# Source histogram: sharing the one-hot lane rows between the Vector and Scalar engines

A Trainium2 kernel in raw Bass, reviewed for correctness before it was run.

## The reference

~~~python
import numpy as np
import jax
import jax.numpy as jnp
def _softmax(x, axis=-1):
    return jax.nn.softmax(x, axis=axis)
def _gelu(x):
    return jax.nn.gelu(x, approximate=True)
def _silu(x):
    return jax.nn.silu(x)
def _sigmoid(x):
    return jax.nn.sigmoid(x)
def _layernorm(x, axis=-1, eps=1e-05):
    m = jnp.mean(x, axis=axis, keepdims=True)
    v = jnp.var(x, axis=axis, keepdims=True)
    return (x - m) / jnp.sqrt(v + eps)
def _scatter_add(tgt, idx, src, axis=0):
    return tgt.at[idx].add(src)
def _segment_sum(src, seg, n):
    return jax.ops.segment_sum(src, seg, n)
kernel_name = 'mk_gnn_resnorm_d4_gnn_r32_eb3e30'
def setup_inputs(seed: int=0):
    np.random.seed(seed)
    _w = jnp.asarray
    def _rec_inputs():
        import jax
        import jax.numpy as jnp
        _gk = jax.random.key(seed)
        x = -0.0005121 + 1.001 * jax.random.normal(jax.random.fold_in(_gk, 1), (3125, 64), jnp.float32)
        _s = jax.random.randint(jax.random.fold_in(_gk, 2), (50000,), 0, 3125, jnp.int32)
        _d = jax.random.randint(jax.random.fold_in(_gk, 3), (50000,), 0, 3125, jnp.int32)
        _loop = jnp.arange(3125, dtype=jnp.int32)
        src = jnp.concatenate([_s, _d, _loop])
        dst = jnp.concatenate([_d, _s, _loop])
        _o = jnp.argsort(dst, stable=True)
        src = src[_o]
        dst = dst[_o]
        edge_attr_16 = -0.00010739 + 0.99994 * jax.random.normal(jax.random.fold_in(_gk, 13), (103125, 16), jnp.float32)
        edge_attr_32 = -5.16925e-05 + 1.00005 * jax.random.normal(jax.random.fold_in(_gk, 14), (103125, 32), jnp.float32)
        edge_weight1 = jax.random.uniform(jax.random.fold_in(_gk, 16), (103125, 1), jnp.float32, 0.0, 0.999999)
        return (x, src, dst, edge_attr_16, edge_attr_32, edge_weight1)
    x, src, dst, edge_attr_16, edge_attr_32, edge_weight1 = _rec_inputs()
    def _L0_gnn_setup():
        import jax, jax.numpy as jnp
        import numpy as np
        N, D, E, DE, DG, H, DOUT = (50000, 64, 25000, 16, 64, 256, 64)
        def mish(x):
            return x * jnp.tanh(jax.nn.softplus(x))
        key = jax.random.key(seed)
        ks = jax.random.split(key, 8)
        return {'nodes': jax.random.normal(ks[0], (N, D), dtype=jnp.float32), 'edges': jax.random.normal(ks[1], (E, DE), dtype=jnp.float32), 'globals_': jax.random.normal(ks[2], (1, DG), dtype=jnp.float32), 'senders': jax.random.randint(ks[3], (E,), 0, N, dtype=jnp.int32), 'receivers': jax.random.randint(ks[4], (E,), 0, N, dtype=jnp.int32), 'We_kernel': jax.random.normal(ks[5], (DE, D), dtype=jnp.float32) * (1.0 / np.sqrt(DE)), 'We_bias': jnp.zeros((D,), dtype=jnp.float32), 'epsilon': jnp.zeros((1, 1), dtype=jnp.float32), 'W1': jax.random.normal(ks[6], (D + DG, H), dtype=jnp.float32) * (1.0 / np.sqrt(D + DG)), 'b1': jnp.zeros((H,), dtype=jnp.float32), 'W2': jax.random.normal(ks[7], (H, DOUT), dtype=jnp.float32) * (1.0 / np.sqrt(H)), 'b2': jnp.zeros((DOUT,), dtype=jnp.float32)}
    _L0_gnn_all = _L0_gnn_setup()
    _L0_gnn_in = {k: v for k, v in _L0_gnn_all.items() if k in ('globals_', 'We_kernel', 'We_bias', 'epsilon', 'W1', 'b1', 'W2', 'b2')}
    del _L0_gnn_all
    def _L1_gnn_setup():
        import jax, jax.numpy as jnp
        import numpy as np
        N_NODES = 3125
        N_EDGES = 100000
        EDGE_OUT = 32
        HID = 128
        NODE_OUT = 64
        N_GRAPHS = 16
        key = jax.random.key(seed)
        ks = jax.random.split(key, 9)
        x = jax.random.normal(ks[0], (N_NODES, 64), dtype=jnp.float32)
        edge_index = jax.random.randint(ks[1], (2, N_EDGES), 0, N_NODES, dtype=jnp.int64)
        edge_attr = jax.random.normal(ks[2], (N_EDGES, EDGE_OUT), dtype=jnp.float32)
        u = jax.random.normal(ks[3], (N_GRAPHS, 1), dtype=jnp.float32)
        batch = jnp.sort(jax.random.randint(ks[4], (N_NODES,), 0, N_GRAPHS, dtype=jnp.int64))
        d_in = 3 * EDGE_OUT + 1
        W1 = jax.random.normal(ks[5], (d_in, HID), dtype=jnp.float32) / np.sqrt(d_in)
        b1 = jnp.zeros((HID,), dtype=jnp.float32)
        W2 = jax.random.normal(ks[6], (HID, NODE_OUT), dtype=jnp.float32) / np.sqrt(HID)
        b2 = jnp.zeros((NODE_OUT,), dtype=jnp.float32)
        return {'x': x, 'edge_index': edge_index, 'edge_attr': edge_attr, 'u': u, 'batch': batch, 'W1': W1, 'b1': b1, 'W2': W2, 'b2': b2}
    _L1_gnn_all = _L1_gnn_setup()
    _L1_gnn_in = {k: v for k, v in _L1_gnn_all.items() if k in ('u', 'W1', 'b1', 'W2', 'b2')}
    del _L1_gnn_all
    def _L2_gnn_setup():
        import math
        import jax, jax.numpy as jnp
        import numpy as np
        N_NODES = 50000
        N_EDGES = 18750
        IN_CH = 64
        HEADS = 2
        C = 64
        HC = HEADS * C
        EDGE_DIM = 32
        def _layernorm(x, g, b, eps=1e-05):
            m = jnp.mean(x, axis=-1, keepdims=True)
            v = jnp.mean(jnp.square(x - m), axis=-1, keepdims=True)
            return (x - m) / jnp.sqrt(v + eps) * g + b
        key = jax.random.key(seed)
        ks = jax.random.split(key, 12)
        s = 0.05
        return {'x': jax.random.normal(ks[0], (N_NODES, IN_CH), jnp.float32), 'edge_index': jax.random.randint(ks[1], (2, N_EDGES), 0, N_NODES, dtype=jnp.int64), 'edge_attr': jax.random.normal(ks[2], (N_EDGES, EDGE_DIM), jnp.float32), 'Wq': s * jax.random.normal(ks[3], (IN_CH, HC), jnp.float32), 'bq': jnp.zeros((HC,), jnp.float32), 'Wk': s * jax.random.normal(ks[4], (IN_CH, HC), jnp.float32), 'bk': jnp.zeros((HC,), jnp.float32), 'Wv': s * jax.random.normal(ks[5], (IN_CH, HC), jnp.float32), 'bv': jnp.zeros((HC,), jnp.float32), 'We': s * jax.random.normal(ks[6], (EDGE_DIM, HC), jnp.float32), 'Wp': s * jax.random.normal(ks[7], (HC, IN_CH), jnp.float32), 'bp': jnp.zeros((IN_CH,), jnp.float32), 'ln1_g': jnp.ones((IN_CH,), jnp.float32), 'ln1_b': jnp.zeros((IN_CH,), jnp.float32), 'ln2_g': jnp.ones((IN_CH,), jnp.float32), 'ln2_b': jnp.zeros((IN_CH,), jnp.float32), 'W1': s * jax.random.normal(ks[8], (IN_CH, IN_CH), jnp.float32), 'b1': jnp.zeros((IN_CH,), jnp.float32), 'W2': s * jax.random.normal(ks[9], (IN_CH, IN_CH), jnp.float32), 'b2': jnp.zeros((IN_CH,), jnp.float32)}
    _L2_gnn_all = _L2_gnn_setup()
    _L2_gnn_in = {k: v for k, v in _L2_gnn_all.items() if k in ('Wq', 'bq', 'Wk', 'bk', 'Wv', 'bv', 'We', 'Wp', 'bp', 'ln1_g', 'ln1_b', 'ln2_g', 'ln2_b', 'W1', 'b1', 'W2', 'b2')}
    del _L2_gnn_all
    def _L3_gnn_setup():
        import jax, jax.numpy as jnp
        import numpy as np
        N_NODES = 50000
        N_EDGES = 25000
        NODE_NF = 64
        HIDDEN_NF = 128
        def _linear_params(key, fan_in, fan_out):
            kw, kb = jax.random.split(key)
            bound = 1.0 / np.sqrt(fan_in)
            W = jax.random.uniform(kw, (fan_in, fan_out), minval=-bound, maxval=bound, dtype=jnp.float32)
            b = jax.random.uniform(kb, (fan_out,), minval=-bound, maxval=bound, dtype=jnp.float32)
            return (W, b)
        key = jax.random.key(seed)
        ks = jax.random.split(key, 8)
        h = jax.random.normal(ks[0], (N_NODES, NODE_NF), dtype=jnp.float32)
        row = jax.random.randint(ks[1], (N_EDGES,), 0, N_NODES)
        col = jax.random.randint(ks[2], (N_EDGES,), 0, N_NODES)
        dist = jax.random.uniform(ks[3], (N_EDGES, 1), dtype=jnp.float32)
        eW1, eb1 = _linear_params(ks[4], 2 * NODE_NF + 1, HIDDEN_NF)
        eW2, eb2 = _linear_params(ks[5], HIDDEN_NF, HIDDEN_NF)
        nW1, nb1 = _linear_params(ks[6], HIDDEN_NF + NODE_NF, HIDDEN_NF)
        nW2, nb2 = _linear_params(ks[7], HIDDEN_NF, NODE_NF)
        return {'h': h, 'row': row, 'col': col, 'dist': dist, 'eW1': eW1, 'eb1': eb1, 'eW2': eW2, 'eb2': eb2, 'nW1': nW1, 'nb1': nb1, 'nW2': nW2, 'nb2': nb2}
    _L3_gnn_all = _L3_gnn_setup()
    _L3_gnn_in = {k: v for k, v in _L3_gnn_all.items() if k in ('eW1', 'eb1', 'eW2', 'eb2', 'nW1', 'nb1', 'nW2', 'nb2')}
    del _L3_gnn_all
    return {'x': x, 'src': src, 'dst': dst, 'edge_attr_16': edge_attr_16, 'edge_attr_32': edge_attr_32, 'edge_weight1': edge_weight1, 'L0_gnn_globals_': _L0_gnn_in['globals_'], 'L0_gnn_We_kernel': _L0_gnn_in['We_kernel'], 'L0_gnn_We_bias': _L0_gnn_in['We_bias'], 'L0_gnn_epsilon': _L0_gnn_in['epsilon'], 'L0_gnn_W1': _L0_gnn_in['W1'], 'L0_gnn_b1': _L0_gnn_in['b1'], 'L0_gnn_W2': _L0_gnn_in['W2'], 'L0_gnn_b2': _L0_gnn_in['b2'], 'L1_gnn_u': _L1_gnn_in['u'], 'L1_gnn_W1': _L1_gnn_in['W1'], 'L1_gnn_b1': _L1_gnn_in['b1'], 'L1_gnn_W2': _L1_gnn_in['W2'], 'L1_gnn_b2': _L1_gnn_in['b2'], 'L2_gnn_Wq': _L2_gnn_in['Wq'], 'L2_gnn_bq': _L2_gnn_in['bq'], 'L2_gnn_Wk': _L2_gnn_in['Wk'], 'L2_gnn_bk': _L2_gnn_in['bk'], 'L2_gnn_Wv': _L2_gnn_in['Wv'], 'L2_gnn_bv': _L2_gnn_in['bv'], 'L2_gnn_We': _L2_gnn_in['We'], 'L2_gnn_Wp': _L2_gnn_in['Wp'], 'L2_gnn_bp': _L2_gnn_in['bp'], 'L2_gnn_ln1_g': _L2_gnn_in['ln1_g'], 'L2_gnn_ln1_b': _L2_gnn_in['ln1_b'], 'L2_gnn_ln2_g': _L2_gnn_in['ln2_g'], 'L2_gnn_ln2_b': _L2_gnn_in['ln2_b'], 'L2_gnn_W1': _L2_gnn_in['W1'], 'L2_gnn_b1': _L2_gnn_in['b1'], 'L2_gnn_W2': _L2_gnn_in['W2'], 'L2_gnn_b2': _L2_gnn_in['b2'], 'L3_gnn_eW1': _L3_gnn_in['eW1'], 'L3_gnn_eb1': _L3_gnn_in['eb1'], 'L3_gnn_eW2': _L3_gnn_in['eW2'], 'L3_gnn_eb2': _L3_gnn_in['eb2'], 'L3_gnn_nW1': _L3_gnn_in['nW1'], 'L3_gnn_nb1': _L3_gnn_in['nb1'], 'L3_gnn_nW2': _L3_gnn_in['nW2'], 'L3_gnn_nb2': _L3_gnn_in['nb2']}
def reference(x, src, dst, edge_attr_16, edge_attr_32, edge_weight1, L0_gnn_globals_, L0_gnn_We_kernel, L0_gnn_We_bias, L0_gnn_epsilon, L0_gnn_W1, L0_gnn_b1, L0_gnn_W2, L0_gnn_b2, L1_gnn_u, L1_gnn_W1, L1_gnn_b1, L1_gnn_W2, L1_gnn_b2, L2_gnn_Wq, L2_gnn_bq, L2_gnn_Wk, L2_gnn_bk, L2_gnn_Wv, L2_gnn_bv, L2_gnn_We, L2_gnn_Wp, L2_gnn_bp, L2_gnn_ln1_g, L2_gnn_ln1_b, L2_gnn_ln2_g, L2_gnn_ln2_b, L2_gnn_W1, L2_gnn_b1, L2_gnn_W2, L2_gnn_b2, L3_gnn_eW1, L3_gnn_eb1, L3_gnn_eW2, L3_gnn_eb2, L3_gnn_nW1, L3_gnn_nb1, L3_gnn_nW2, L3_gnn_nb2):
    import jax
    import jax.numpy as jnp
    def _L0_gnn_ref(nodes, edges, globals_, senders, receivers, We_kernel, We_bias, epsilon, W1, b1, W2, b2):
        import jax, jax.numpy as jnp
        import numpy as np
        N, D, E, DE, DG, H, DOUT = (50000, 64, 25000, 16, 64, 256, 64)
        def mish(x):
            return x * jnp.tanh(jax.nn.softplus(x))
        num_nodes = nodes.shape[-2]
        sent = jnp.take(nodes, senders, axis=0)
        edge_feat = mish(sent + edges @ We_kernel + We_bias)
        aggr = jax.ops.segment_sum(edge_feat, receivers, num_segments=num_nodes)
        nodes = (1.0 + epsilon) * nodes + aggr
        glob = jnp.repeat(globals_, num_nodes, axis=-2)
        nodes = jnp.concatenate([nodes, glob], axis=-1)
        hidden = mish(nodes @ W1 + b1)
        out = hidden @ W2 + b2
        return out
    def _L1_gnn_ref(x, edge_index, edge_attr, u, batch, W1, b1, W2, b2):
        import jax, jax.numpy as jnp
        import numpy as np
        N_NODES = 3125
        N_EDGES = 100000
        EDGE_OUT = 32
        HID = 128
        NODE_OUT = 64
        N_GRAPHS = 16
        N = x.shape[0]
        row = edge_index[0]
        seg_sum = jax.ops.segment_sum(edge_attr, row, num_segments=N)
        seg_max = jax.ops.segment_max(edge_attr, row, num_segments=N)
        cnt = jax.ops.segment_sum(jnp.ones((edge_attr.shape[0], 1), edge_attr.dtype), row, num_segments=N)
        seg_mean = seg_sum / jnp.maximum(cnt, 1.0)
        seg_max = jnp.where(cnt > 0, seg_max, 0.0)
        h = jnp.concatenate([seg_sum, seg_max, seg_mean, u[batch]], axis=1)
        h = jax.nn.relu(h @ W1 + b1)
        return h @ W2 + b2
    def _L2_gnn_ref(x, edge_index, edge_attr, Wq, bq, Wk, bk, Wv, bv, We, Wp, bp, ln1_g, ln1_b, ln2_g, ln2_b, W1, b1, W2, b2):
        import math
        import jax, jax.numpy as jnp
        import numpy as np
        N_NODES = 50000
        N_EDGES = 18750
        IN_CH = 64
        HEADS = 2
        C = 64
        HC = HEADS * C
        EDGE_DIM = 32
        def _layernorm(x, g, b, eps=1e-05):
            m = jnp.mean(x, axis=-1, keepdims=True)
            v = jnp.mean(jnp.square(x - m), axis=-1, keepdims=True)
            return (x - m) / jnp.sqrt(v + eps) * g + b
        n = x.shape[0]
        residual = x
        h = _layernorm(x, ln1_g, ln1_b)
        q = (h @ Wq + bq).reshape(n, HEADS, C)
        k = (h @ Wk + bk).reshape(n, HEADS, C)
        v = (h @ Wv + bv).reshape(n, HEADS, C)
        src, tgt = (edge_index[0], edge_index[1])
        e = (edge_attr @ We).reshape(-1, HEADS, C)
        qi = q[tgt]
        kj = k[src] + e
        vj = v[src] + e
        alpha = jnp.sum(qi * kj, axis=-1) / math.sqrt(C)
        amax = jax.ops.segment_max(alpha, tgt, num_segments=n)
        ex = jnp.exp(alpha - amax[tgt])
        den = jax.ops.segment_sum(ex, tgt, num_segments=n)
        a = ex / (den[tgt] + 1e-08)
        agg = jax.ops.segment_sum(a[:, :, None] * vj, tgt, num_segments=n)
        out = agg.reshape(n, HC) @ Wp + bp
        out = out + residual
        res2 = out
        o = _layernorm(out, ln2_g, ln2_b)
        o = jax.nn.gelu(o @ W1 + b1, approximate=False) @ W2 + b2
        return o + res2
    def _L3_gnn_ref(h, row, col, dist, eW1, eb1, eW2, eb2, nW1, nb1, nW2, nb2):
        import jax, jax.numpy as jnp
        import numpy as np
        N_NODES = 50000
        N_EDGES = 25000
        NODE_NF = 64
        HIDDEN_NF = 128
        def _linear_params(key, fan_in, fan_out):
            kw, kb = jax.random.split(key)
            bound = 1.0 / np.sqrt(fan_in)
            W = jax.random.uniform(kw, (fan_in, fan_out), minval=-bound, maxval=bound, dtype=jnp.float32)
            b = jax.random.uniform(kb, (fan_out,), minval=-bound, maxval=bound, dtype=jnp.float32)
            return (W, b)
        edge_in = jnp.concatenate([h[row], h[col], dist], axis=1)
        e = jax.nn.silu(edge_in @ eW1 + eb1)
        e = jax.nn.silu(e @ eW2 + eb2)
        agg = jax.ops.segment_sum(e, row, num_segments=h.shape[0])
        node_in = jnp.concatenate([h, agg], axis=1)
        out = jax.nn.silu(node_in @ nW1 + nb1) @ nW2 + nb2
        return out
    edge_index = jnp.stack([src, dst])
    batch0 = jnp.zeros((3125,), jnp.int32)
    x = _layernorm(x + _L0_gnn_ref(x, edge_attr_16, L0_gnn_globals_, src, dst, L0_gnn_We_kernel, L0_gnn_We_bias, L0_gnn_epsilon, L0_gnn_W1, L0_gnn_b1, L0_gnn_W2, L0_gnn_b2), axis=-1)
    x = _layernorm(x + _L1_gnn_ref(x, edge_index, edge_attr_32, L1_gnn_u, batch0, L1_gnn_W1, L1_gnn_b1, L1_gnn_W2, L1_gnn_b2), axis=-1)
    x = _layernorm(x + _L2_gnn_ref(x, edge_index, edge_attr_32, L2_gnn_Wq, L2_gnn_bq, L2_gnn_Wk, L2_gnn_bk, L2_gnn_Wv, L2_gnn_bv, L2_gnn_We, L2_gnn_Wp, L2_gnn_bp, L2_gnn_ln1_g, L2_gnn_ln1_b, L2_gnn_ln2_g, L2_gnn_ln2_b, L2_gnn_W1, L2_gnn_b1, L2_gnn_W2, L2_gnn_b2), axis=-1)
    x = _layernorm(x + _L3_gnn_ref(x, src, dst, edge_weight1, L3_gnn_eW1, L3_gnn_eb1, L3_gnn_eW2, L3_gnn_eb2, L3_gnn_nW1, L3_gnn_nb1, L3_gnn_nW2, L3_gnn_nb2), axis=-1)
    return x
_drawn_inputs = setup_inputs
def setup_inputs(seed=0):
    import zlib
    import numpy as np
    out = dict(_drawn_inputs(seed))
    spreads = {'L0_gnn_We_bias': (0.0, 0.1),
     'L0_gnn_b1': (0.0, 0.8),
     'L0_gnn_b2': (0.0, 0.8),
     'L1_gnn_b1': (0.0, 0.287),
     'L1_gnn_b2': (0.0, 0.1),
     'L2_gnn_bq': (0.0, 0.8),
     'L2_gnn_bk': (0.0, 2.0),
     'L2_gnn_bv': (0.0, 0.294),
     'L2_gnn_bp': (0.0, 0.1),
     'L2_gnn_ln1_g': (1.0, 0.6),
     'L2_gnn_ln1_b': (0.0, 0.8),
     'L2_gnn_ln2_g': (1.0, 0.6),
     'L2_gnn_ln2_b': (0.0, 2.0),
     'L2_gnn_b1': (0.0, 0.774),
     'L2_gnn_b2': (0.0, 0.1)}
    factors = {'edge_weight1': 30.836,
     'L1_gnn_u': 2.67,
     'L2_gnn_Wq': 8.0,
     'L2_gnn_Wk': 8.0,
     'L2_gnn_We': 4.039,
     'L3_gnn_nb1': 4.453}
    for name, (base, spread) in spreads.items():
        noise = np.random.default_rng([zlib.crc32(name.encode()), seed]).standard_normal(out[name].shape)
        drawn = base * np.exp(spread * noise) if base else spread * noise
        out[name] = jnp.asarray(drawn.astype(out[name].dtype))
    for name, factor in factors.items():
        out[name] = (out[name] * factor).astype(out[name].dtype)
    return out
~~~

## The kernel before

This version read memory that it had not written, or went out of bounds:

~~~text
RuntimeError: Attempt to read data for sbuf tensor h_lane (id: 43) accessed memory that's uninitialized
~~~

Parts that the change does not touch are left out, as marked.

~~~python
from contextlib import ExitStack
import concourse.bass as bass
from concourse import mybir
P = 128
D = 64
NODES = 3125
BLOCKS = -(-NODES // P)
NP_ = BLOCKS * P
EDGES = 103125
TPC = 4
CH = TPC * P
TILES = 808
EP = TILES * P
CHUNKS = TILES // TPC
DE = 32
RECF = DE + 1
REC = RECF + 1
GB = 5
GROUPS = BLOCKS // GB
BIG = 1.0e38
STREAMS_D, STREAMS_S = 2, 4
UNITS = CHUNKS // 2
RING = 4
LN_EPS = 1e-5
CAP = 20.0
ALU = mybir.AluOpType
ACT = mybir.ActivationFunctionType
# ... lines 28 to 30 left out
AX = mybir.AxisListType.X
C_EYE, C_BEFORE, C_UPPER, C_IOTA, C_ONES, C_SPARE = 0, P, 2 * P, 3 * P, 4 * P, 5 * P
C_COLS = 5 * P + BLOCKS
# ... lines 34 to 68 left out
def program(nc, a, out):
    top = ExitStack()
    def dram(name, shape, dt=F32):
        return nc.dram_tensor(name, shape, dt).ap()
    rec_s = dram("rec_s", (EP, REC))
    keep_f = dram("keep_f", (EP + NP_, 1))
    keep = {k: dram("keep_" + k, (EP,), BF16) for k in "sd"}
    run0 = dram("run0", (EP, D))
    run1 = dram("run1", (EP, 2 * DE))
    run2 = dram("run2", (EP, 130))
    run3 = dram("run3", (EP, P))
    q_rows = dram("q_rows", (EP + NP_, P))
    a_rows = dram("a_rows", (EP + NP_, P))
    kv_tab = dram("kv_tab", (NP_, 2 * P))
    b_tab = dram("b_tab", (NP_, P))
    with top:
        def sb(name, shape, dt=F32, ctx=top):
            return ctx.enter_context(nc.sbuf_tensor(name, shape, dt))
        taken_sems = []
        def sem(name):
            taken_sems.append(nc.alloc_semaphore(name=name))
            return taken_sems[-1]
        gate = top.enter_context(nc.semaphore("gate"))
        def hold(eng):
            eng.sem_inc(gate, 1)
        def end_stage():
            nc.all_engine_barrier()
            nc.clear_and_free_semaphores(taken_sems)
            taken_sems.clear()
            nc.all_engine_barrier()
        consts = sb("consts", [P, C_COLS])
        eye = consts[:, C_EYE:C_EYE + P]
        before = consts[:, C_BEFORE:C_BEFORE + P]
        upper = consts[:, C_UPPER:C_UPPER + P]
        iota = consts[:, C_IOTA:C_IOTA + P]
        ones = consts[:, C_ONES:C_ONES + P]
        spare = consts[:, C_SPARE:C_SPARE + BLOCKS]
        eye_b = sb("eye_b", [P, P], BF16)
        src_i = sb("src_i", [P, TILES], I32)
        ids_s = sb("ids_s", [P, TILES], I32)
        weight_s = sb("weight_s", [P, TILES])
        x = sb("x", [P, BLOCKS, D])
        end_i = [sb(f"end_i{k}", [P, BLOCKS], I32) for k in "sd"]
        has = [sb(f"has{k}", [P, BLOCKS]) for k in "sd"]
        count = [sb(f"count{k}", [P, BLOCKS]) for k in "sd"]
        start = [sb(f"start{k}", [P, BLOCKS]) for k in "sd"]
        mark_i = [sb(f"mark_i{k}", [P, BLOCKS], I32) for k in "sd"]
        spans = [sb("span_s", [P, STREAMS_S - 1, BLOCKS]), sb("span_d", [P, STREAMS_D - 1, BLOCKS])]
        eps_col = sb("eps_col", [P, 1])
        def bank(name, ctx, parts, *shape, dt=F32):
            t = ctx.enter_context(nc.psum_tensor(name, [P, 512 * 4 // (2 if dt == BF16 else 4)], dt))
            n = 1
            for d in shape:
                n *= d
            v = t[0:parts, 0:n]
            return v.rearrange("p (a b) -> p a b", a=shape[0]) if len(shape) == 2 else v
        def tile_cols(ap, t, per):
            return ap.rearrange("f (p t) -> f t p", t=per)[:, t, :]
        def bcast_mid(ap, n):
            return ap.unsqueeze(1).to_broadcast([ap.shape[0], n, ap.shape[-1]])
        def bcast_last(ap, n):
            return ap.unsqueeze(2).to_broadcast([ap.shape[0], ap.shape[1], n])
        early_ctx = ExitStack()
        early_x = sb("early_x", [P, UNITS, D], F32, early_ctx)
        sort = ExitStack()
        keys_i = sb("keys_i", [P, 2, TILES], I32, sort)
        half_i = sb("half_i", [P, 2, 2, TILES], I32, sort)
        key = sb("key", [P, TILES], F32, sort)
        lane = [sb(f"lane{k}", [P, TILES], BF16, sort) for k in "sd"]
        blk = [sb(f"blk{k}", [P, TILES], BF16, sort) for k in "sd"]
        iota_b = sb("iota_b", [P, P], BF16, sort)
        zero_b = sb("zero_b", [P, P], BF16, sort)
        near = sb("near", [P, 2, TILES], I32, sort)
        keep_d = sb("keep_d_sb", [P, TILES], BF16, sort)
        bits = sb("bits", [P, TILES], F32, sort)
        bits_b = sb("bits_b", [P, TILES], BF16, sort)
        keep1_f = sb("keep1_f", [P, TILES + BLOCKS], F32, sort)
        zero_f = sb("zero_f", [P, 1], F32, sort)
        dst_sums = sort.enter_context(nc.psum_tensor("dst_sums", [P, 512], F32))[:, 0:BLOCKS]
        def load_keys():
            loaded, split, made = sem("k_loaded"), sem("k_split"), sem("k_made")
            with nc.Block() as block:
                @block.sync
                def _(sp):
                    sp.dma_start(consts[:, :], a["consts"]).then_inc(loaded, 16)
                    sp.dma_start(keys_i[:, 0, :], a["src_cols"]).then_inc(loaded, 16)
                    sp.dma_start(keys_i[:, 1, :], a["dst_cols"]).then_inc(loaded, 16)
                    sp.dma_start(src_i[:, :], a["src_rows"]).then_inc(loaded, 16)
                    for k in range(2):
                        sp.dma_start(near[:, k, :], a["dst_after"][1 - k:EP + 1 - k].rearrange("(p f) -> p f", p=P)).then_inc(loaded, 16)
                    sp.dma_start(x[:, :, :], a["x"].rearrange("(b p) f -> p b f", p=P)).then_inc(loaded, 16)
                @block.vector
                def _(dve):
                    dve.memset(eps_col[:, :], LN_EPS)
                    dve.wait_ge(loaded, 112)
                    for k in range(2):
                        dve.tensor_scalar(half_i[:, k, 0, :], keys_i[:, k, :], P - 1, None,
                                          ALU.bitwise_and).then_inc(split, 1)
                        dve.tensor_scalar(half_i[:, k, 1, :], keys_i[:, k, :], 7, None,
                                          ALU.logical_shift_right).then_inc(split, 1)
                    dve.tensor_copy(eye_b[:, :], eye)
                    dve.tensor_copy(iota_b[:, :], iota)
                    dve.tensor_copy(key[:, :], keys_i[:, 0, :])
                    dve.wait_ge(split, 4)
                    for k in range(2):
                        dve.tensor_copy(lane[k][:, :], half_i[:, k, 0, :])
                        last = dve.tensor_copy(blk[k][:, :], half_i[:, k, 1, :])
                    last = dve.tensor_tensor(keep_d[:, :], near[:, 0, :], near[:, 1, :], ALU.is_equal)
                    last.then_inc(made, 1)
                    dve.wait_ge(made, 1)
        def source_histogram(sums):
            with ExitStack() as ctx:
                idx = sb("h_idx", [P, RING, 1], I32, ctx)
                early = sb("h_early", [P, RING, D], F32, ctx)
                idx_made, moved = sem("h_idxs"), sem("h_moved")
                got = [sem(f"h_got{s}") for s in range(RING)]
                deep = 2 * RING
                hot_lane = sb("h_lane", [P, deep, TPC, P], BF16, ctx)
                hot_blk = sb("h_blk", [P, deep, TPC, BLOCKS], BF16, ctx)
                zeroed, lanes, blks, added, final = (sem("h_" + n) for n in ("zeroed", "lanes", "blks", "added", "final"))
                with nc.Block() as block:
                    @block.vector
                    def _(dve):
                        dve.memset(zero_b[:, :], 0.0).then_inc(zeroed, 1)
                        def hot(ch):
                            wait(dve, added, ch.n + 1 - deep)
                            dve.tensor_tensor(hot_lane[:, ch.s, 0:TPC - 1], bcast_mid(iota_b[:, :], TPC - 1),
                                              bcast_last(lane[0][:, bass.ds(ch.n * TPC, TPC - 1)], P),
                                              ALU.is_equal).then_inc(lanes, 1)
                            dve.tensor_tensor(hot_blk[:, ch.s], bcast_mid(iota_b[:, 0:BLOCKS], TPC),
                                              bcast_last(blk[0][:, bass.ds(ch.n * TPC, TPC)], BLOCKS),
                                              ALU.is_equal).then_inc(blks, 1)
                        pipeline(dve, [(hot, 0)], ring=deep)
                    @block.gpsimd
                    def _(pool):
                        def gather(un):
                            wait(pool, got[un.s], un.landed_before(1))
                            pool.tensor_copy(idx[:, un.s], src_i[:, bass.ds(un.n * TPC, 1)]).then_inc(idx_made, 1)
                            wait(pool, idx_made, un.n + 1)
                            wait(pool, moved, un.n + 1 - RING)
                            hold(pool)
                            pool.indirect_dma_start(early[:, un.s, :], None, a["x"],
                                                    bass.IndirectOffsetOnAxis(idx[:, un.s, 0:1], 0)).then_inc(got[un.s], 16)
                        pipeline(pool, [(gather, 0)], UNITS, RING)
                    @block.scalar
                    def _(act):
                        def move(un):
                            wait(act, got[un.s], un.landed(1))
                            act.copy(early_x[:, bass.ds(un.n, 1), :], early[:, un.s:un.s + 1, :]).then_inc(moved, 1)
                        pipeline(act, [(move, 0)], UNITS, RING)
                        act.wait_ge(moved, UNITS)
                    @block.tensor
                    def _(pe):
                        pe.wait_ge(zeroed, 1)
                        pe.matmul(sums, zero_b[:, :], zero_b[:, 0:BLOCKS], start=True, stop=False)
                        def add(ch):
                            wait(pe, lanes, ch.n + 1)
                            wait(pe, blks, ch.n + 1)
                            for t in range(TPC):
                                mm = pe.matmul(sums, hot_lane[:, ch.s, t], hot_blk[:, ch.s, t], start=False, stop=False)
                            mm.then_inc(added, 1)
                        pipeline(pe, [(add, 0)], ring=deep)
                        pe.matmul(sums, zero_b[:, :], zero_b[:, 0:BLOCKS], start=False, stop=True).then_inc(final, 1)
                        pe.wait_ge(final, 1)
        def starts(k, sums):
            tag = "p" + "sd"[k]
            with ExitStack() as ctx:
                tot = ctx.enter_context(nc.psum_tensor(tag + "_tot", [P, 2, 64], F32))
                w = sb(tag + "_w", [P, 6, BLOCKS], F32, ctx)
                copied, prefixed, chain = sem(tag + "_copied"), sem(tag + "_prefixed"), sem(tag + "_chain")
                with nc.Block() as block:
                    @block.vector
                    def _(dve):
                        links = [0]
                        def link(ins):
                            links[0] += 1
                            ins.then_inc(chain, 1)
                            dve.wait_ge(chain, links[0])
                        dve.tensor_copy(count[k][:, :], sums).then_inc(copied, 1)
                        dve.wait_ge(copied, 1)
                        dve.wait_ge(prefixed, 1)
                        below, total = tot[:, 0, 0:BLOCKS], tot[:, 1, 0:BLOCKS]
                        incl, excl, nz, t0, t1, t2 = (w[:, j, :] for j in range(6))
                        link(dve.tensor_copy(t0, total))
                        link(dve.tensor_tensor_scan(incl, t0, ones[:, 0:BLOCKS], 0.0, ALU.add, ALU.mult))
                        link(dve.tensor_tensor(excl, incl, t0, ALU.subtract))
                        link(dve.tensor_tensor(start[k][:, :], excl, below, ALU.add))
                        link(dve.tensor_scalar(has[k][:, :], count[k][:, :], 0.0, None, ALU.is_gt))
                        link(dve.scalar_tensor_tensor(t1, start[k][:, :], -1.0, count[k][:, :], ALU.add, ALU.add))
                        link(dve.tensor_tensor(end_i[k][:, :], t1, has[k][:, :], ALU.mult))
                        link(dve.tensor_tensor(t1, start[k][:, :], spare, ALU.subtract))
                        link(dve.tensor_tensor(t2, t1, has[k][:, :], ALU.mult))
                        link(dve.tensor_tensor(mark_i[k][:, :], t2, spare, ALU.add))
                        link(dve.tensor_tensor(t1, start[k][:, :], count[k][:, :], ALU.add))
                        streams = spans[k].shape[1] + 1
                        for j in range(1, streams):
                            border = float(j * EP // streams)
                            link(dve.tensor_scalar(t0, t1, border, None, ALU.is_gt))
                            link(dve.scalar_tensor_tensor(spans[k][:, j - 1, :], start[k][:, :], border, t0,
                                                          ALU.is_lt, ALU.mult))
                    @block.tensor
                    def _(pe):
                        pe.wait_ge(copied, 1)
                        pe.matmul(tot[:, 0, 0:BLOCKS], upper, count[k][:, :], start=True, stop=True)
                        pe.matmul(tot[:, 1, 0:BLOCKS], ones, count[k][:, :], start=True, stop=True).then_inc(prefixed, 1)
        def sort_by_source():
            with ExitStack() as ctx:
                hot_lane = sb("r_lane", [P, RING, TPC, P], BF16, ctx)
                hot_blk = sb("r_blk", [P, RING, TPC, BLOCKS], BF16, ctx)
                hot_t = sb("r_hot_t", [P, RING, TPC * P], F32, ctx)
                dlane = sb("r_dlane", [P, RING, TPC, P], BF16, ctx)
                dblk = sb("r_dblk", [P, RING, TPC, BLOCKS], BF16, ctx)
                row = sb("r_row", [P, RING, CH], I32, ctx)
                junk = sb("r_junk", [P, RING, TPC, P], BF16, ctx)
                seen = sb("r_seen", [P, RING, TPC, BLOCKS], F32, ctx)
                picked = sb("r_picked", [P, RING, TPC, BLOCKS], F32, ctx)
                place = sb("r_place", [P, RING, TPC], F32, ctx)
                inside = sb("r_inside", [P, RING, TPC], F32, ctx)
                place_i = sb("r_place_i", [P, RING, TPC], I32, ctx)
                rec = sb("r_rec", [P, RING, TPC, REC], F32, ctx)
                flip = [bank(f"r_flip{s}", ctx, P, TPC * P, dt=BF16) for s in range(2)]
                hist = [bank(f"r_hist{s}", ctx, P, TPC, BLOCKS) for s in range(2)]
                got = [bank(f"r_got{s}", ctx, P, TPC, BLOCKS) for s in range(2)]
                hot_made, eq_made, flipped, flip_copied = sem("r_hot"), sem("r_eq"), sem("r_flip"), sem("r_flipc")
                hist_made, seen_made, got_made, pick_made = sem("r_hist"), sem("r_seen"), sem("r_got"), sem("r_pick")
                place_made, place_cast, seeded = sem("r_place"), sem("r_cast"), sem("r_seeded")
                keep1_made, id_made = sem("r_keep1"), sem("r_id")
                dhot_made, dadded, final = sem("r_dhot"), sem("r_dadded"), sem("r_final")
                inited, marked, read, narrowed, written = (sem("r_" + n) for n in ("inited", "marked", "read", "narrow", "written"))
# ... lines 298 to 300 left out
                with nc.Block() as block:
# ... lines 302 to 323 left out
                    def _(dve):
# ... lines 325 to 328 left out
                        def hots(ch):
                            cols = bass.ds(ch.n * TPC, TPC)
                            wait(dve, hist_made, ch.n + 1 - RING)
                            wait(dve, place_cast, ch.n + 1 - RING)
                            dve.tensor_tensor(hot_lane[:, ch.s], bcast_mid(iota_b[:, :], TPC),
                                              bcast_last(lane[0][:, cols], P), ALU.is_equal).then_inc(hot_made, 1)
                            dve.tensor_tensor(hot_blk[:, ch.s], bcast_mid(iota_b[:, 0:BLOCKS], TPC),
                                              bcast_last(blk[0][:, cols], BLOCKS), ALU.is_equal).then_inc(hot_made, 1)
                            wait(dve, row_in[ch.s], ch.landed(1))
# ... lines 338 to 342 left out
                        def dst_hots(ch):
                            cols = bass.ds(ch.n * TPC, TPC)
                            wait(dve, dadded, ch.n + 1 - RING)
                            dve.tensor_tensor(dlane[:, ch.s], bcast_mid(iota_b[:, :], TPC),
                                              bcast_last(lane[1][:, cols], P), ALU.is_equal).then_inc(dhot_made, 1)
                            dve.tensor_tensor(dblk[:, ch.s], bcast_mid(iota_b[:, 0:BLOCKS], TPC),
                                              bcast_last(blk[1][:, cols], BLOCKS), ALU.is_equal).then_inc(dhot_made, 1)
                        def follow(ch):
# ... lines 351 to 370 left out
                    def _(pe):
                        pe.wait_ge(seeded, 1)
                        def products(ch):
                            wait(pe, hot_made, (ch.n + 1) * 2)
                            wait(pe, flip_copied, ch.n - 1)
                            for t in range(TPC):
                                mm = pe.transpose(flip[ch.p][:, t * P:(t + 1) * P], hot_lane[:, ch.s, t], eye_b[:, :])
                            mm.then_inc(flipped, 1)
                            wait(pe, seen_made, ch.n - 1)
                            for t in range(TPC):
                                for j in range(t + 1):
                                    mm = pe.matmul(hist[ch.p][:, t, :], hot_lane[:, ch.s, j], hot_blk[:, ch.s, j],
                                                   start=(j == 0), stop=(j == t))
                            mm.then_inc(hist_made, 1)
# ... lines 385 to 475 left out
        def norm(tag, src, dst, gain=None, shift=None):
            with ExitStack() as ctx:
# ... lines 478 to 481 left out
                with nc.Block() as block:
# ... lines 483 to 501 left out
                    def _(act):
                        act.wait_ge(var_made, 1)
                        act.activation(stat[:, 3, :], stat[:, 2, :], ACT.Sqrt, bias=eps_col[:, :],
                                       scale=1.0 / D).then_inc(rooted, 1)
        def node_product(tag, src, width, w2, cols, emit, arrival=None,
                         rows=None, k=None, sparse=None, dense=None):
            with ExitStack() as ctx:
                part = sb(tag + "_part", [P, 2, GB, width], F32, ctx)
                flat = sb(tag + "_flat", [width, 2, GB * P], F32, ctx)
                flip = ctx.enter_context(nc.psum_tensor(tag + "_flip", [width, 2 * 512], F32))
                prod = ctx.enter_context(nc.psum_tensor(tag + "_prod", [P, GB, 512 if cols > 64 else 64], F32))
# ... lines 513 to 573 left out
        def node_mlp(tag, parts, w2, bias1, bias2, func, dst, add, arrival=None, beside=None):
            halves = len(w2)
            hid_w = w2[0].shape[0]
            N = len(parts)
            with ExitStack() as ctx:
                part = [sb(f"{tag}_part{i}", [P, 2, GB, w], F32, ctx) for i, (_, w, _) in enumerate(parts)]
                flat = [sb(f"{tag}_flat{i}", [w, 2, GB * P], F32, ctx) for i, (_, w, _) in enumerate(parts)]
                flip = [ctx.enter_context(nc.psum_tensor(f"{tag}_flip{i}", [w, 2 * 512], F32)) for i, (_, w, _) in enumerate(parts)]
                hid_ps = [ctx.enter_context(nc.psum_tensor(f"{tag}_hid{h}", [hid_w, 2 * 512], F32)) for h in range(halves)]
# ... lines 583 to 590 left out
                with nc.Block() as block:
# ... lines 592 to 598 left out
                    def _(act):
# ... lines 600 to 610 left out
                        def activate(gr):
                            wait(act, made, gr.n - 1)
                            for h in range(halves):
                                wait(act, hidden, gr.n * halves + (h + 1))
                                if func == "mish":
                                    wait(act, acted, (gr.n - 1) * halves)
                                    act.activation(y[:, gr.s, h], hid_ps[h][:, 0:GB * P], ACT.Identity,
                                                   bias=bias1[h]).then_inc(read, 1)
                                else:
                                    act.activation(hid[:, gr.s, h], hid_ps[h][:, 0:GB * P], func, bias=bias1[h]).then_inc(read, 1)
                            if func == "mish":
                                for h in range(halves):
# ... lines 623 to 687 left out
        def edges01():
            with ExitStack() as ctx:
# ... lines 690 to 701 left out
                J, W = STREAMS_S, 2 * P
# ... lines 703 to 710 left out
                back1 = [bank(f"e1_back{s}", ctx, P, 4, P) for s in range(2)]
                zero = sb("e0_zero", [P, EP // UNITS], F32, ctx)
                zeroed, cleared, early_moved = sem("e0_zeroed"), sem("e0_cleared"), sem("e0_early")
                with nc.Block() as block:
# ... lines 715 to 719 left out
                load([(we[0:16, 0:D], a["L0_We_kernel"]), (we[16:32, D:P], a["L0_We_kernel"]),
                      (be[0:D, :], a["L0_We_bias"].rearrange("(p o) -> p o", o=1)),
                      (be[D:P, :], a["L0_We_bias"].rearrange("(p o) -> p o", o=1))], "e0w")
                (idx_made, z_made, y_made, cap_made, u_made, w_made, den_made, r_made, t_made, m_made, scanned, flipped0,
                 copied0) = (sem("e0_" + n) for n in ("si", "sz", "sy", "sc", "su", "sw", "sd", "sr", "st", "sm", "ss", "sf", "so"))
                flat_made, fresh_made, summed, topped, flipped1, copied1, ids_made, sided = (
# ... lines 726 to 737 left out
                with nc.Block() as block:
                    @block.gpsimd
                    def _(pool):
                        def gather(un):
                            wait(pool, got[un.s], un.landed_before(2 * TPC - 1))
                            pool.tensor_copy(idx[:, un.s], src_halves[:, :, bass.ds(un.n * TPC, TPC)]).then_inc(idx_made, 1)
                            wait(pool, idx_made, un.n + 1)
                            wait(pool, z_made, un.n + 1 - RING)
                            hold(pool)
                            for q in range(TPC):
                                for h in range(2):
                                    if (q, h) == (0, 0):
                                        continue
                                    pool.indirect_dma_start(sent_x[:, un.s, q, h, :], None, a["x"],
                                                            bass.IndirectOffsetOnAxis(idx[:, un.s, h, q:q + 1], 0)
                                                            ).then_inc(got[un.s], 16)
                        pipeline(pool, [(gather, 0)], UNITS, RING)
                    @block.sync
                    def _(sp):
# ... lines 757 to 777 left out
                        def clear(un):
                            for table in (q_rows, a_rows):
                                sp.dma_start(table[bass.ds(un.n * (EP // UNITS), EP // UNITS), :].rearrange("(p t) f -> p (t f)", p=P),
                                             zero[:, :]).then_inc(cleared, 16)
                        pipeline(sp, [(fetch, 0), (fetch_keep0, 2), (clear, 2)], UNITS, RING)
                        sp.wait_ge(cleared, 2 * UNITS * 16)
                    @block.tensor
                    def _(pe):
# ... lines 786 to 815 left out
                        def turn_out0(un):
# ... lines 817 to 821 left out
                            mm.then_inc(flipped0, 1)
                        pipeline(pe, [(turn_in, 0), (make_z, 0), (turn_out1, 2), (turn_out0, 4)], UNITS, RING)
                    @block.scalar
                    def _(act):
# ... lines 826 to 845 left out
                        def front1(un):
# ... lines 847 to 849 left out
                            wait(act, topped, un.n - 1)
                            act.activation(fresh[:, un.p], keep1[:, un.s], ACT.Copy, bias=-BIG, scale=BIG).then_inc(fresh_made, 1)
                        def bias(un):
                            wait(act, z_made, un.n + 1)
                            wait(act, cap_made, un.n + 1 - RING)
                            wait(act, m_made, un.n + 1 - RING)
                            act.activation(y[:, un.s], z[un.p], ACT.Identity, bias=be[:, :]).then_inc(y_made, 1)
                        def lift(un):
                            wait(act, w_made, un.n + 1)
                            wait(act, r_made, un.n - 1)
                            act.activation(den[:, un.p], w[:, un.p], ACT.Copy, bias=2.0).then_inc(den_made, 1)
                        def expo(un):
                            wait(act, cap_made, un.n + 1)
                            wait(act, w_made, un.n - 1)
                            act.activation(u[:, un.p], cap[:, un.p], ACT.Exp).then_inc(u_made, 1)
                        pipeline(act, [(move_early, 0), (bias, 1), (lift, 2), (expo, 1), (front1, 0), (store1, 3), (store0, 5)], UNITS, RING)
                        for s in range(2):
                            act.wait_ge(out0[s], uses_of(s, UNITS, 2) * 16)
                            act.wait_ge(out1[s], uses_of(s, UNITS, 2) * 16)
                    @block.vector
                    def _(dve):
# ... lines 871 to 897 left out
                        def layer1(un):
# ... lines 899 to 910 left out
                            dve.tensor_tensor_scan(tops[:, un.p], fresh[:, un.p], flat[un.p],
                                                   -BIG if un.first else tops[:, 1 - un.p, W - 1:W],
                                                   ALU.add, ALU.max).then_inc(topped, 1)
                        pipeline(dve, [(square, 2), (bound, 1), (mish, 3), (layer1, 1)], UNITS, RING)
                        dve.wait_ge(ids_made, UNITS * 2)
        def edges2():
            with ExitStack() as ctx:
# ... lines 918 to 936 left out
                names = ("idx", "q", "k", "v", "qf", "qk", "al", "fresh", "edge", "top", "last", "rel", "low", "drop", "pr", "fade",
                         "pv", "num", "den", "flip", "copy")
                (idx_made, q_made, k_made, v_made, filled, qk_made, al_made, fresh_made, edge_made, top_made, last_made,
                 rel_made, low_made, drop_made, pr_made, fade_made, pv_made, num_made, den_made, flipped, copied) = (
                     sem("e2_s" + n) for n in names)
                got, q_in, loaded, stored = ([sem(f"e2_{n}{s}") for s in range(RING)] for n in ("got", "qi", "ld", "st_"))
                with nc.Block() as block:
                    @block.gpsimd
                    def _(pool):
                        def gather(ch):
                            wait(pool, got[ch.s], ch.landed_before(TPC))
                            pool.tensor_copy(idx[:, ch.s], src_i[:, bass.ds(ch.n * TPC, TPC)]).then_inc(idx_made, 1)
                            wait(pool, idx_made, ch.n + 1)
                            wait(pool, v_made, ch.n + 1 - RING)
                            hold(pool)
# ... lines 952 to 1013 left out
                    def _(act):
                        def front(ch):
                            wait(act, loaded[ch.s], ch.landed(2))
                            wait(act, top_made, ch.n + 1 - RING)
                            act.activation(fresh[:, ch.s], keep2[:, ch.s], ACT.Copy, bias=-BIG, scale=BIG).then_inc(fresh_made, 1)
                        def weigh(ch):
                            wait(act, rel_made, ch.n + 1)
                            wait(act, pr_made, ch.n - 1)
                            act.activation(low[:, ch.p], rel[:, ch.p], ACT.Relu).then_inc(low_made, 1)
                            wait(act, fade_made, ch.n - 1)
                            act.activation(drop[:, ch.p], rel[:, ch.p], ACT.Relu, scale=-1.0).then_inc(drop_made, 1)
                            wait(act, low_made, ch.n + 1)
                            wait(act, den_made, ch.n + 1 - RING)
                            act.activation(pr[:, ch.s], low[:, ch.p], ACT.Exp, scale=-D ** -0.5).then_inc(pr_made, 1)
                            wait(act, drop_made, ch.n + 1)
                            wait(act, num_made, ch.n + 1 - RING)
                            act.activation(fade[:, ch.s], drop[:, ch.p], ACT.Exp, scale=-D ** -0.5).then_inc(fade_made, 1)
                        def store(ch):
                            wait(act, flipped, ch.n + 1)
# ... lines 1033 to 1090 left out
        def edges3():
            with ExitStack() as ctx:
# ... lines 1093 to 1108 left out
                names = ("idx", "fold", "a", "z", "af", "zs", "h1", "z2", "h2", "scan", "flip", "copy")
                (idx_made, folded, a_made, z_made, filled, zs_made, h1_made, z2_made, h2_made, scanned, flipped, copied) = (
                    sem("e3_s" + n) for n in names)
                got, a_in = ([sem(f"e3_{n}{s}") for s in range(RING)] for n in ("got", "ai"))
                kept, stored = [sem(f"e3_kp{s}") for s in range(RING)], [sem(f"e3_st{s}") for s in range(2)]
                with nc.Block() as block:
                    @block.gpsimd
                    def _(pool):
                        def gather(ch):
                            wait(pool, idx_made, ch.n + 1)
                            wait(pool, z_made, ch.n + 1 - RING)
                            hold(pool)
# ... lines 1121 to 1167 left out
                    def _(act):
                        def index(ch):
                            wait(act, got[ch.s], ch.landed_before(TPC))
                            act.copy(idx[:, ch.s], ids_s[:, bass.ds(ch.n * TPC, TPC)]).then_inc(idx_made, 1)
                        def first(ch):
                            wait(act, zs_made, ch.n + 1)
                            wait(act, z2_made, ch.n - 1)
                            act.activation(h1[:, ch.p], zs[:, ch.p], ACT.Silu, bias=b1[:, :]).then_inc(h1_made, 1)
                        def second(ch):
                            wait(act, z2_made, ch.n + 1)
                            wait(act, scanned, ch.n - 1)
                            act.activation(h2[:, ch.p], z2[ch.p], ACT.Silu, bias=b2[:, :]).then_inc(h2_made, 1)
                        def store(ch):
                            wait(act, flipped, ch.n + 1)
# ... lines 1182 to 1227 left out
        def bias_column(tag, w_rows, vec, base, dst, ctx):
            halves = len(dst)
            ps = ctx.enter_context(nc.psum_tensor(tag + "_ps", [P, halves], F32))
            made, added = sem(tag + "_made"), sem(tag + "_added")
            with nc.Block() as block:
                @block.tensor
# ... lines 1234 to 1238 left out
                def _(dve):
                    dve.wait_ge(made, 1)
                    for h in range(halves):
                        last = dve.tensor_tensor(dst[h], ps[:, h:h + 1], base[h], ALU.add)
                        last.then_inc(added, 1)
                    dve.wait_ge(added, halves)
        def nodes01():
            with ExitStack() as ctx:
# ... lines 1247 to 1301 left out
                small("n1s", [
# ... lines 1303 to 1308 left out
                    lambda dve: dve.tensor_tensor(cat[:, :, 2 * DE:3 * DE], agg1[:, :, 0:DE],
                                                  bcast_last(inv[:, 1, :], DE), ALU.mult)])
                node_mlp("n1m", [(cat, 3 * DE, w11)], [w21[:, :]], [b11[:, :]], b21[:, :], ACT.Relu, x, x)
                norm("n1n", x, x)
        def store_rows(tag, pairs):
# ... lines 1314 to 1320 left out
        def tables2():
            with ExitStack() as ctx:
                h = sb("t2_h", [P, BLOCKS, D], F32, ctx)
                g, b = sb("t2_g", [P, D], F32, ctx), sb("t2_b", [P, D], F32, ctx)
                w = sb("t2_w", [D, 3 * P], F32, ctx)
                bias = sb("t2_bias", [P, 3 * P], F32, ctx)
                qkv = sb("t2_qkv", [P, BLOCKS, 3 * P], F32, ctx)
                pairs = [(g[:, :], a["L2_ln1_g"].partition_broadcast(P)), (b[:, :], a["L2_ln1_b"].partition_broadcast(P))]
                for j, n in enumerate("qkv"):
                    pairs.append((w[:, j * P:(j + 1) * P], a["L2_W" + n]))
                    pairs.append((bias[:, j * P:(j + 1) * P], a["L2_b" + n].partition_broadcast(P)))
                load(pairs, "t2")
                norm("t2n", x, h, g[:, :], b[:, :])
                node_product("t2p", h, D, w[:, :], 3 * P, lambda dve, i, rows: dve.tensor_tensor(
                    qkv[:, bass.ds(i * GB, GB), :], rows, bcast_mid(bias[:, :], GB), ALU.add),
                             None, qkv, 1, q_rows, kv_tab)
        def nodes2():
# ... lines 1338 to 1383 left out
        with sort:
            load_keys()
            with nc.psum_tensor("src_sums", [P, 512], F32) as src_sums:
# ... lines 1387 to 1407 left out
def kernel(**inputs):
# ... lines 1409 to 1427 left out
    arrays = {
        "consts": consts, "heads": heads,
        "x": pad_rows(v["x"], NP_),
        "src_flat": src, "dst_after": np.concatenate([np.full(1, -1, dst.dtype), dst]), "src_cols": np.ascontiguousarray(src.reshape(TILES, P).T),
        "src_rows": np.ascontiguousarray(src.reshape(CHUNKS, P, TPC).transpose(1, 0, 2).reshape(P, TILES)),
        "dst_cols": np.ascontiguousarray(dst.reshape(TILES, P).T),
        "rec_f": np.concatenate([ea32, weight], axis=1),
        "attr16_t": np.ascontiguousarray(ea16.T), "attr32_t": np.ascontiguousarray(ea32.T),
# ... lines 1436 to 1441 left out
    a = {k: nc.dram_tensor("in_" + k, t.shape, mybir.dt.from_np(t.dtype), kind="ExternalInput").ap()
         for k, t in arrays.items()}
    out = nc.dram_tensor("out", (NP_, D), F32, kind="ExternalOutput").ap()
# ... lines 1445 to 1448 left out
~~~

## The change

The source histogram multiplies one-hot lane rows by one-hot block rows on the Tensor engine, and the Vector engine that builds those rows is the busy one. This version has the Scalar engine build the last of the four lane rows of every chunk as `relu(1 - |iota - lane|)`, from a negated lane column prepared in `load_keys`. The Scalar engine works in units of two chunks on the same eight-deep ring, and the Tensor engine waits for its rows on a new semaphore.

~~~diff
--- before.py
+++ after.py
@@ -136,8 +136,9 @@
         key = sb("key", [P, TILES], F32, sort)
         lane = [sb(f"lane{k}", [P, TILES], BF16, sort) for k in "sd"]
         blk = [sb(f"blk{k}", [P, TILES], BF16, sort) for k in "sd"]
         iota_b = sb("iota_b", [P, P], BF16, sort)
+        minus_lane = sb("minus_lane", [P, TILES], F32, sort)
         zero_b = sb("zero_b", [P, P], BF16, sort)
         near = sb("near", [P, 2, TILES], I32, sort)
         keep_d = sb("keep_d_sb", [P, TILES], BF16, sort)
         bits = sb("bits", [P, TILES], F32, sort)
@@ -172,18 +173,20 @@
                     dve.wait_ge(split, 4)
                     for k in range(2):
                         dve.tensor_copy(lane[k][:, :], half_i[:, k, 0, :])
                         last = dve.tensor_copy(blk[k][:, :], half_i[:, k, 1, :])
+                    dve.tensor_scalar(minus_lane[:, :], half_i[:, 0, 0, :], -1.0, None, ALU.mult)
                     last = dve.tensor_tensor(keep_d[:, :], near[:, 0, :], near[:, 1, :], ALU.is_equal)
                     last.then_inc(made, 1)
                     dve.wait_ge(made, 1)
         def source_histogram(sums):
             with ExitStack() as ctx:
+                deep = 2 * RING
                 idx = sb("h_idx", [P, RING, 1], I32, ctx)
                 early = sb("h_early", [P, RING, D], F32, ctx)
-                idx_made, moved = sem("h_idxs"), sem("h_moved")
+                far = sb("h_far", [P, deep, P], BF16, ctx)
+                idx_made, moved, fars, lasts = sem("h_idxs"), sem("h_moved"), sem("h_fars"), sem("h_lasts")
                 got = [sem(f"h_got{s}") for s in range(RING)]
-                deep = 2 * RING
                 hot_lane = sb("h_lane", [P, deep, TPC, P], BF16, ctx)
                 hot_blk = sb("h_blk", [P, deep, TPC, BLOCKS], BF16, ctx)
                 zeroed, lanes, blks, added, final = (sem("h_" + n) for n in ("zeroed", "lanes", "blks", "added", "final"))
                 with nc.Block() as block:
@@ -211,20 +214,30 @@
                                                     bass.IndirectOffsetOnAxis(idx[:, un.s, 0:1], 0)).then_inc(got[un.s], 16)
                         pipeline(pool, [(gather, 0)], UNITS, RING)
                     @block.scalar
                     def _(act):
+                        def last_hots(un):
+                            wait(act, added, un.n * 2 + (2 - deep))
+                            for j in range(2):
+                                act.activation(far[:, un.s * 2 + j, :], iota_b[:, :], ACT.Abs,
+                                               bias=minus_lane[:, bass.ds((un.n * 2 + j) * TPC + (TPC - 1), 1)]).then_inc(fars, 1)
+                            wait(act, fars, un.n * 2 + 2)
+                            for j in range(2):
+                                act.activation(hot_lane[:, un.s * 2 + j, TPC - 1], far[:, un.s * 2 + j, :], ACT.Relu, bias=ones[:, 0:1],
+                                               scale=-1.0).then_inc(lasts, 1)
                         def move(un):
                             wait(act, got[un.s], un.landed(1))
                             act.copy(early_x[:, bass.ds(un.n, 1), :], early[:, un.s:un.s + 1, :]).then_inc(moved, 1)
-                        pipeline(act, [(move, 0)], UNITS, RING)
+                        pipeline(act, [(last_hots, 0), (move, 0)], UNITS, RING)
                         act.wait_ge(moved, UNITS)
                     @block.tensor
                     def _(pe):
                         pe.wait_ge(zeroed, 1)
                         pe.matmul(sums, zero_b[:, :], zero_b[:, 0:BLOCKS], start=True, stop=False)
                         def add(ch):
                             wait(pe, lanes, ch.n + 1)
                             wait(pe, blks, ch.n + 1)
+                            wait(pe, lasts, ch.n + 1)
                             for t in range(TPC):
                                 mm = pe.matmul(sums, hot_lane[:, ch.s, t], hot_blk[:, ch.s, t], start=False, stop=False)
                             mm.then_inc(added, 1)
                         pipeline(pe, [(add, 0)], ring=deep)
~~~

## The check

The check is the build for the chip, then a run in the instruction-level simulator with its race detector on. The run must end, and the outputs must be finite and agree with the reference within bounds. The ways it can end:

A. it passes
B. a data race: two accesses to the same memory (SBUF, PSUM or DRAM) that nothing orders, a PSUM bank conflict among them
C. a semaphore race: a wait that different increments can meet, or an increment or clear that is not ordered with a wait and can change what the wait sees
D. deadlock or hang: instructions wait on each other for ever, whether the build finds the cycle, the simulator stops, or the run times out
E. NaN or inf turns up in an output or on the way
F. wrong values: finite, but they differ from the reference by more than the check allows
G. a read of memory that was never written or still holds another tile's data, or an access out of bounds
H. the build refuses the kernel: no space, an operand or instruction that the hardware rules do not allow, or a check of the builder such as low-precision accumulation
I. the chip stops the program with an error

## The review, before the run

**Earlier failure.** The Vector engine writes only `hot_lane[:, ch.s, 0:TPC - 1]`, while the Tensor engine reads every `t` in `range(TPC)`. Row 3 of each slot had no writer. Now `last_hots` writes `hot_lane[:, un.s * 2 + j, TPC - 1]`.

**Slots.** Chunk `2*un + j` uses slot `(2*un + j) % 8`. The writer uses `(un % 4) * 2 + j`, which is the same number. UNITS is 101 and CHUNKS is 202, so every chunk has its row. The bias column `(un.n * 2 + j) * TPC + (TPC - 1)` is column 3 of that chunk. Its maximum is 807, inside 808.

**Row ready before the matmul.** Each Relu increments `lasts` once, in chunk order. `wait(pe, lasts, ch.n + 1)` therefore covers chunk `ch.n`, and the total is 202.

**Reuse of `hot_lane`.** The unit waits for `added` to reach `2*un - 6`. That is the end of chunk `2*(un-4) + 1`, the last reader of either slot. The first four units get -6, -4, -2 and 0. They need no wait, like the existing `un.n + 1 - RING` waits. The Vector and Scalar engines write disjoint bytes.

**`far`.** Both Abs results are awaited by `wait(act, fars, un.n * 2 + 2)` before either Relu reads. Overwriting after four units is ordered transitively. `added` at `2*un - 6` implies that the Tensor engine saw `lasts` at the same value, so the old Relus have finished reading.

**Inputs from the earlier block.** `minus_lane` is written after `wait_ge(split, 4)` and before the Vector instruction that increments `made`, which is awaited. `iota_b` precedes it too. `ones` lies in `consts`, loaded under `loaded >= 112`. The Scalar engine has no wait of its own on these, so the crossing depends on the join at the end of the `load_keys` block. The Pool engine's read of `src_i` already depends on the same join.

**Deadlock.** The Scalar engine runs `last_hots(un)` and then `move(un)`. `last_hots(un)` needs matmuls only up to unit `un-4`, whose Scalar rows are earlier in its stream. `move(un)` needs gather `un`, which needs `moved` only up to unit `un-4`. Vector work depends on `added` eight chunks back. No cycle appears.

**Semaphores.** `fars` and `lasts` are incremented only by the Scalar engine. The Tensor engine consumes `lasts` to 202, and the Scalar engine consumes `fars` to 202. `added` has one producer and now two waiters, which is harmless.

**Values.** `half_i` is 0 to 127 and its negative is exact in fp32. `|iota - lane|` is an integer up to 127, exact in bf16. `relu(1 - far)` is 1 at equality and 0 elsewhere, which is what `is_equal` gives. The Trainium skill's "ScalarE: Activation LUTs" page says ACTIVATE applies scale and bias before the function and takes per-partition pointer biases. It also says relu and abs are in every table set.

**Space.** `minus_lane` costs 3232 bytes per partition and `far` 2048. The visible total in this stage is near 110 KB, and `sort_by_source` near 135 KB. The Trainium skill's "SBUF — State Buffer" page gives about 208 KB usable. PSUM is unchanged.

**Least trusted place.** `bias=minus_lane[:, bass.ds(...)]` is a pointer operand whose address depends on the loop variable. The other Scalar biases whose operand can be seen are static, and the indirect DMA code copies its index column to a fixed slot first. If the builder does not accept a register-held bias address, the build refuses. Otherwise the operand is an ordinary `[P, 1]` fp32 column. A smaller risk is that the earlier version stopped in this stage, so that run tested nothing later; the change does not touch those stages.

Chances: A 75%, B 4%, C 2%, D 3%, E 1%, F 4%, G 3%, H 7%, I 1%.

Forecast: A

## The result

The version passed the check.

## Why

Two runs bear on this. The version before stopped with `Attempt to read data for sbuf tensor h_lane (id: 43) accessed memory that's uninitialized`. There the Vector engine wrote only `hot_lane[:, ch.s, 0:TPC - 1]`, while the Tensor engine read all four rows. The version after passes, and the new row writer, `last_hots`, is the change that supplies row 3. That pair settles the cause of the earlier stop. No run with one wait left out is shown, so what follows rests on counting.

**Coverage.** CHUNKS is 808 / 4 = 202 and UNITS is 101. Each unit writes two rows, into slots `un.s * 2 + j`, which equal `(2*un + j) % 8`. The column `(un.n * 2 + j) * TPC + (TPC - 1)` runs from 3 to 807 in a tensor of 808 columns. One column more would leave the tensor on the last chunk and count the wrong edge before it (not run).

**Row before matmul.** `wait(pe, lasts, ch.n + 1)` meets one increment per Relu, in chunk order, 202 in all. Without it nothing orders the Scalar engine's write with `hot_lane[:, ch.s, t]` at t = 3. `lanes` and `blks` come from the Vector engine and say nothing about this row (not run).

**Slot reuse.** `wait(act, added, un.n * 2 + (2 - deep))` asks for 2*un - 6, the count after chunk 2*un - 7. That chunk is the last reader of the unit's second slot. A count one lower would let the second write overlap that read (not run).

**Scratch.** `wait(act, fars, un.n * 2 + 2)` puts both Abs writes before the Relu reads. Reuse of `far` four units later has no wait of its own. It holds because `added` at 2*un - 6 implies that `lasts` reached 2*un - 6, so the Relus of unit un - 4 have ended.

**No cycle.** On the Scalar engine `last_hots(un)` stands before `move(un)`. Its wait needs Scalar rows only through unit un - 4, which stand earlier in the same stream; the Vector rows of those chunks wait for `added` eight chunks back. The gather that `move(un)` waits for needs `moved` only through unit un - 4.

**Inputs.** `minus_lane` is computed after `dve.wait_ge(split, 4)`, ahead of the instruction that increments `made`. The Scalar engine has no wait on it in the histogram block, so the join at the end of the `load_keys` block has to order them. The pass agrees with that join, but its code is not printed.

**Values.** Lanes are 0 to 127, so the differences are small integers, exact in bf16. `scale=-1.0` with `bias=ones[:, 0:1]` gives 1 at distance 0 and 0 or less at any other distance, which Relu sets to 0. This is the same pattern that `is_equal` gives.

**What stays open.** The bodies of `wait` and `pipeline` are left out, so `un.s` as the unit number modulo the ring, the order of `last_hots` before `move`, and the treatment of the targets -6, -4, -2 and 0 are inferred from like uses elsewhere. The pass shows that the build accepts a bias whose column comes from `bass.ds` with the loop index. Whether the kernel became faster is not shown.

## On a chip

No chip run is shown. The simulator pass leaves open whether the activation tables active at run time give exactly 1 and 0 for these Abs and Relu steps; the Trainium skill's "ScalarE: Activation LUTs" page lists both functions as fillers in every set with a budget of 1 ULP, and warns that a function missing from the active set gives wrong results without a fault. Any gain in time is also open, since nothing shown measures it.

## The review in hindsight

The forecast was right. The deciding step was to match the slot numbers of a two-chunk unit with those of a single chunk and then to turn `un.n * 2 + (2 - deep)` into the chunk it stands for. The review also saw that `far` has no reuse wait of its own and closed that through `lasts` and `added`, which is the least visible ordering in the change.

The place it trusted least, the pointer bias at `minus_lane[:, bass.ds(...)]`, was a question for the builder that the printed code could not answer, and 7% for H was a fair price. Code that stood in the kernel already made it less strange: `act.copy(idx[:, ch.s], ids_s[:, bass.ds(ch.n * TPC, TPC)])` has the Scalar engine read a tensor operand at a loop-dependent column. The review could have cited it, though it does not prove the case for a bias operand. No real flaw stands in the argument.

## What to carry to other kernels

When part of a tile moves from one engine to another, check that the two writers together cover everything the reader touches; the earlier run here stopped because one row of four had no writer. Then look for the wait that puts the second writer's work before the reader, and for the wait that holds the second writer until its slot has been read. If the new writer works in larger units than the reader, convert every wait target into the last chunk it covers, and compare slot numbers on both sides. Where scratch has no reuse wait of its own, look for the chain of other waits that covers it, and write that chain out.
